# A change to a kernel

A Trainium2 kernel in raw Bass. Each change is traced through the code before it is run; then its result is given, and at the end why.

## The inputs

From the reference program:

~~~python
kernel_name = 'mk_xattn_seq_d4_seqx_r8_0d7540'
~~~

The reference program's inputs, by name, type and shape:

~~~text
x: float32 [8, 128, 128]
ctx_1024: float32 [8, 128, 128]
mask_BxS2_ff1: float32 [8, 128]
L0_xattn_wq: float32 [128, 128]
L0_xattn_wk: float32 [128, 128]
L0_xattn_wv: float32 [128, 128]
L0_xattn_wo: float32 [128, 128]
L0_xattn_bo: float32 [128]
L0_xattn_ln_gamma: float32 [128]
L0_xattn_ln_beta: float32 [128]
L1_xattn_wq: float32 [128, 1024]
L1_xattn_wk: float32 [128, 1024]
L1_xattn_wv: float32 [128, 1024]
L1_xattn_wo: float32 [1024, 128]
L1_xattn_norm_w: float32 [128]
L2_xattn_qkv_w: float32 [384, 128]
L2_xattn_sa_out_w: float32 [128, 128]
L2_xattn_sa_out_b: float32 [128]
L2_xattn_r_w1: float32 [128, 128]
L2_xattn_r_b1: float32 [128]
L2_xattn_r_w2: float32 [1, 128]
L2_xattn_r_b2: float32 [1]
L2_xattn_ca_in_w: float32 [384, 128]
L2_xattn_ca_in_b: float32 [384]
L2_xattn_ca_out_w: float32 [128, 128]
L2_xattn_ca_out_b: float32 [128]
L2_xattn_ff_w1: float32 [512, 128]
L2_xattn_ff_b1: float32 [512]
L2_xattn_ff_w2: float32 [128, 512]
L2_xattn_ff_b2: float32 [128]
L2_xattn_n1_g: float32 [128]
L2_xattn_n1_b: float32 [128]
L2_xattn_n2_g: float32 [128]
L2_xattn_n2_b: float32 [128]
L2_xattn_n3_g: float32 [128]
L2_xattn_n3_b: float32 [128]
L3_xattn_Wq: float32 [16, 128, 8]
L3_xattn_bq: float32 [16, 8]
L3_xattn_Wk: float32 [16, 128, 8]
L3_xattn_bk: float32 [16, 8]
L3_xattn_Wv: float32 [16, 128, 8]
L3_xattn_bv: float32 [16, 8]
L3_xattn_Wo: float32 [128, 128]
L3_xattn_bo: float32 [128]
L3_xattn_gamma: float32 [128]
L3_xattn_beta: float32 [128]
~~~

## The kernel

This version passes the check below. Parts that the changes do not touch are left out, as marked.

~~~python
from contextlib import ExitStack
import numpy as np
import concourse.bass as bass
from concourse import mybir
P = 128
B = 8
T = B * P
HALF = T // 2
H = 16
E = 8
HD = 64
NT = H * HD // P
FF = 512
BLOCK = 64
# ... lines 15 to 19 left out
AX = mybir.AxisListType
# ... lines 21 to 31 left out
WIDTH = {"a1": 2 * H * HD, "v1": H * HD, "o1": H * HD, "f1": FF, "f2": FF}
# ... lines 33 to 41 left out
def build(nc, xt_d, x_d, ctxt_d, mask_d, wmat_d, wcol_d, wrow_d, out_d):
    ctx = ExitStack()
    with ctx:
        def sb(name, shape, dt=F32):
            return ctx.enter_context(nc.sbuf_tensor(name, shape, dt))
        sems = {}
        def sem(name):
            if name not in sems:
                sems[name] = ctx.enter_context(nc.semaphore(name))
            return sems[name]
        wmat = sb("wmat", [P, N_MAT])
        wcol = sb("wcol", [P, len(COLS)])
        wrow = sb("wrow", [P, len(ROWS) * P])
        x = sb("x", [P, B, P])
        resid = sb("resid", [P, B, P])
        xn = sb("xn", [P, B, P])
        xnT = sb("xnT", [P, T])
        ctxT = sb("ctxT", [P, T])
        pad = xn[:, :, :].rearrange("p b t -> p (b t)")
        stackA = sb("stackA", [P, H * T], BF16)
        stackB = sb("stackB", [P, H * T], BF16)
        region = sb("region", [P, 8832])
        parts = sb("parts", [P, 6, T], BF16)
        rest = sb("rest", [P, 4, HALF])
        probs = sb("probs", [P, 2, T])
        vall = sb("vall", [P, B, P])
        vpad = sb("vpad", [P, 2, 4, SLOT])
        opad = sb("opad", [P, SLOT])
        onorm = sb("onorm", [P, 2, P])
        rsum = sb("rsum", [P, 2, P])
        maxs = sb("maxs", [P, 2, H])
        mres = sb("mres", [P, 2, 2, H])
        mparts = sb("mparts", [P, 2, 3, H], BF16)
        mrow = sb("mrow", [3 * H, 2, P], BF16)
        stats6 = sb("stats6", [P, B, 6])
        stats = sb("stats", [P, B, 2])
        rstd = sb("rstd", [P, B])
        half_ = sb("half_", [P, B])
# ... lines 80 to 86 stand in the diff
        zeros = sb("zeros", [P, T], BF16)
        ones = sb("ones", [P, T], BF16)
        rows = sb("rows", [H, 3, T], BF16)
        stackC = region[:, 0:8192].bitcast(BF16)
        psum = ctx.enter_context(nc.psum_tensor("psum", [P, 8, 512], F32))
        def bank(n, k=1):
            return psum[:, n, :] if k == 1 else psum[:, n:n + k, :].rearrange("p a n -> p (a n)")
        def mat(name):
            return wmat[:, MAT_AT[name][0]:MAT_AT[name][1]]
# ... lines 96 to 98 left out
        def row(name, n=1):
            i = ROWS.index(name)
            return wrow[:, i * P:(i + 1) * P].unsqueeze(1).broadcast_to([P, n, P])
        def tok(ap):
            return ap.rearrange("p (b t) -> p b t", t=P)
        class Layer:
# ... lines 105 to 110 left out
            PER = dict(q_mm=2, k_mm=2, v_mm=2, q_p0=2, q_p1=2, q_p2=2, k_p0=2, k_p1=2, k_p2=2, q_rest=2,
                       k_rest=2, q_stacked0=96, q_stacked1=96, k_stacked0=96, k_stacked1=96, smax_mm=2 * B,
                       max_done=2 * B, msplit=4 * B, mparts=B, mT_mm=B, mT_read=B, mrow_in0=8 * B, mrow_in1=8 * B,
                       s_mm=2 * B, exp_done=2 * B, pv_mm=2 * B, vpad_in=B, v_out=2, rsum=B, onorm=B,
                       z_mm=B, z_read=B, q_kept=0, k_kept=0, rows_done=0)
            def sem(self, what):
                return sem(what)
            def past(self, what):
                return ["L0", "L2", "LC", "L3"].index(self.n) * self.PER[what]
        L0 = Layer("L0", "q0", "k0", "v0", "o0", E ** -0.5, stackB, pad, ctxT, padded=True)
        L2 = Layer("L2", "q2", "k2", "v2", "o2", P ** -0.5, stackB, xnT, xnT, self_attn=True)
        LC = Layer("LC", "qc", "kc", "vc", "oc", E ** -0.5, stackC, ctxT, ctxT, "bq_c", "bk_c", "bv_c")
        L3 = Layer("L3", "q3", "k3", "v3", "o3", E ** -0.5, stackB, ctxT, ctxT, "bq_3", "bk_3", "bv_3")
        def heads(e):
            return [(s, 2 * e + s // 4, s % 4) for s in range(8)]
        def pe_kv(e, L):
            for g in range(2):
                mm = e.matmul(bank(2 + g), mat(L.k), L.k_in[:, g * HALF:(g + 1) * HALF], start=True, stop=True)
                mm.then_inc(L.sem("k_mm"), 1)
            for g in range(2):
                for b in range(4):
                    at = (4 * g + b) * P
                    mm = e.matmul(bank(4 + g)[:, b * P:(b + 1) * P], L.v_in[:, at:at + P], mat(L.v),
                                  start=True, stop=True)
                mm.then_inc(L.sem("v_mm"), 1)
# ... lines 136 to 143 left out
        def act_split(e, L, which):
            name = "qk"[which]
            bias = L.bk if which else L.bq
            for g in range(2):
                e.wait_ge(L.sem(f"{name}_mm"), L.past(f"{name}_mm") + g + 1)
                if L.self_attn:
                    e.wait_ge(L.sem(f"{name}_kept"), L.past(f"{name}_kept") + g + 1)
                    src = masked(which, g)
                else:
                    src = bank((2 if which else 6) + g)
                e.activation(parts[:, 3 * which, g * HALF:(g + 1) * HALF], src, ACT.Identity,
                             bias=col(bias) if bias else 0.0).then_inc(L.sem(f"{name}_p0"), 1)
        def masked(which, g):
            return probs[:, which, g * HALF:(g + 1) * HALF]
        def dve_split(e, L, which):
            name = "qk"[which]
            bias = L.bk if which else L.bq
            for g in range(2):
                if L.self_attn:
# ... lines 163 to 168 left out
                    src = masked(which, g)
                else:
                    src = bank((2 if which else 6) + g)
# ... lines 172 to 176 left out
        def pool_split(e, L, which):
            name = "qk"[which]
            for g in range(2):
                e.wait_ge(L.sem(f"{name}_rest"), L.past(f"{name}_rest") + g + 1)
                at = slice(g * HALF, (g + 1) * HALF)
# ... lines 182 to 186 left out
        def sync_stack(e, L, which, g):
# ... lines 188 to 190 left out
            at = slice(g * HALF, (g + 1) * HALF)
# ... lines 192 to 198 left out
        def pe_scores_max(e, L, b):
# ... lines 200 to 204 left out
                e.wait_ge(L.sem("v_out"), L.past("v_out") + 2)
# ... lines 206 to 212 left out
            for half in range(2):
                if b >= 1:
                    e.wait_ge(L.sem("max_done"), L.past("max_done") + 2 * b + half - 1)
                for s, i, j in heads(half):
                    at = (4 * i + j) * T + b * P
                    first = not L.self_attn or s % 4 == 0
                    mm = e.matmul(bank(2 * half, 2)[:, s * P:(s + 1) * P], stackA[:, at:at + P],
                                  L.kstack[:, at:at + P], start=(s % 4 == 0 or not L.self_attn),
                                  stop=not L.self_attn, skip_group_check=True)
                    if L.self_attn and s % 4 == 3:
                        mm = e.matmul(bank(2 * half + s // 4), identB[:, :], causal[:, 0, :],
                                      start=False, stop=True, skip_group_check=True)
                mm.then_inc(L.sem("smax_mm"), 1)
        def pe_max_rows(e, L, b):
            e.wait_ge(L.sem("mparts"), L.past("mparts") + b + 1)
            if b >= 3:
                e.wait_ge(L.sem("z_read"), L.past("z_read") + b - 2)
            t = bank(6 + (b + 1) % 2)[0:3 * H, 384:384 + P // 2].bitcast(BF16)
            e.transpose(t, mparts[:, b % 2, :, :].rearrange("p a h -> p (a h)"), identB[:, :])\
             .then_inc(L.sem("mT_mm"), 1)
        def pe_scores(e, L, b, half):
# ... lines 234 to 236 left out
                e.wait_ge(L.sem("exp_done"), L.past("exp_done") + 2 * b + half)
            for s, i, j in heads(half):
                at = (4 * i + j) * T + b * P
                mm = e.matmul(bank(4, 2)[:, s * P:(s + 1) * P], L.kstack[:, at:at + P],
                              stackA[:, at:at + P], start=(s % 4 == 0 or not L.self_attn),
                              stop=not L.self_attn, skip_group_check=True)
                if L.self_attn and s % 4 == 3:
                    mm = e.matmul(bank(4 + s // 4), identB[:, :], causal[:, 1, :],
                                  start=False, stop=True, skip_group_check=True)
            mm.then_inc(L.sem("s_mm"), 1)
        def pe_out(e, L, b, half):
            e.wait_ge(L.sem("exp_done"), L.past("exp_done") + 2 * b + half + 1)
# ... lines 249 to 252 left out
                    e.wait_ge(L.sem("z_read"), L.past("z_read") + b - 1)
                e.wait_ge(L.sem("mT_read"), L.past("mT_read") + min(b + 2, B))
# ... lines 255 to 259 left out
            for n, (s, i, j) in enumerate(heads(half)):
                pt = probs[:, half, s * P:(s + 1) * P]
                rows_ = slice(32 * j, 32 * j + 32)
                mm = e.matmul(o[rows_, P:2 * P], opad[:, 32 * i:32 * i + 32], pt,
                              start=False, stop=(i == 3), skip_group_check=True)
            mm.then_inc(L.sem("pv_mm"), 1)
# ... lines 266 to 268 left out
                     start=True, stop=True).then_inc(L.sem("z_mm"), 1)
# ... lines 270 to 284 left out
        def act_max_rows(e, L, b):
            e.wait_ge(L.sem("mT_mm"), L.past("mT_mm") + b + 1)
            if b >= 2:
                e.wait_ge(L.sem(f"mrow_in{b % 2}"), L.past(f"mrow_in{b % 2}") + 16 * (b // 2))
            t = bank(6 + (b + 1) % 2)[0:3 * H, 384:384 + P // 2].bitcast(BF16)
            e.copy(mrow[:, b % 2, :], t).then_inc(L.sem("mT_read"), 1)
        def act_exp(e, L, b, half):
            e.wait_ge(L.sem("s_mm"), L.past("s_mm") + 2 * b + half + 1)
            if b >= 1:
                e.wait_ge(L.sem("pv_mm"), L.past("pv_mm") + 2 * b + half - 1)
            e.activation(probs[:, half, :], bank(4, 2), ACT.Exp, scale=L.scale)\
             .then_inc(L.sem("exp_done"), 1)
# ... lines 297 to 303 left out
        def sync_attn(e, L):
            for b in range(B):
                e.wait_ge(L.sem("mT_read"), L.past("mT_read") + b + 1)
                e.dma_start(stack_rows(stackA, ROW_MAX, 3)[:, :, b * P:(b + 1) * P], mrow[:, b % 2, :])\
                 .then_inc(L.sem(f"mrow_in{b % 2}"), 16)
        def pool_v(e, L, b):
            if True:
                e.wait_ge(L.sem("v_out"), L.past("v_out") + b // 4 + 1)
                if b >= 2:
                    e.wait_ge(L.sem("pv_mm"), L.past("pv_mm") + 2 * b - 2)
# ... lines 314 to 316 left out
        def pool_attn(e, L):
            for b in range(B + 2):
                if b < B:
                    pool_split_max(e, L.sem("msplit"), L.past("msplit"), L.sem("max_done"), L.past("max_done"),
                                   L.sem("mT_mm"), L.past("mT_mm"), L.sem("mparts"), b)
                if b >= 2:
                    pool_v(e, L, b - 2)
        def dve_max(e, L, b):
            w = b % 2
            for half in range(2):
                e.wait_ge(L.sem("smax_mm"), L.past("smax_mm") + 2 * b + half + 1)
# ... lines 328 to 334 stand in the diff
            e.wait_ge(L.sem("pv_mm"), L.past("pv_mm") + 2 * b + 2)
            e.reciprocal(rsum[:, b % 2, :], o[:, P:2 * P]).then_inc(L.sem("rsum"), 1)
            e.wait_ge(L.sem("rsum"), L.past("rsum") + b + 1)
            if b >= 2:
                e.wait_ge(L.sem("z_mm"), L.past("z_mm") + b - 1)
            e.tensor_tensor(onorm[:, b % 2, :], o[:, 0:P], rsum[:, b % 2, :], ALU.mult)\
             .then_inc(L.sem("onorm"), 1)
        def dve_z(e, L, b):
            e.wait_ge(L.sem("z_mm"), L.past("z_mm") + b + 1)
            e.wait_ge(sem(f"resid_{L.n}"), 1)
            e.tensor_tensor(x[:, b, :], bank(6 + b % 2)[:, 2 * P:3 * P], resid[:, b, :], ALU.add)\
             .then_inc(L.sem("z_read"), 1)
            dve_stats(e, L.n, b, L.sem("z_read"), L.past("z_read"))
        def dve_stats(e, n, b, ready, past=0):
            e.wait_ge(ready, past + b + 1)
            e.bn_stats(stats6[:, b, :], x[:, b, :]).then_inc(sem(f"bn_{n}"), 1)
            e.wait_ge(sem(f"bn_{n}"), b + 1)
            e.bn_aggr(stats[:, b, :], stats6[:, b, :]).then_inc(sem(f"stats_{n}"), 1)
# ... lines 353 to 359 left out
        def dve_v(e, L):
            for g in range(2):
                e.wait_ge(L.sem("v_mm"), L.past("v_mm") + g + 1)
                out, src = vall[:, 4 * g:4 * g + 4, :], tok(bank(4 + g))
                if L.bv:
                    e.tensor_tensor(out, src, row(L.bv, 4), ALU.add).then_inc(L.sem("v_out"), 1)
                else:
                    e.tensor_copy(out, src).then_inc(L.sem("v_out"), 1)
        def pool_resid(e, n, bias, ready=None):
            if ready:
                e.wait_ge(sem(ready[0]), ready[1])
            e.tensor_tensor(resid[:, :, :], x[:, :, :], row(bias, B), ALU.add).then_inc(sem(f"resid_{n}"), 1)
        def pool_rstd(e, n, src, kind, eps):
            e.wait_ge(sem(f"stats_{src}"), B)
# ... lines 374 to 378 left out
            e.tensor_scalar(rstd[:, :], var, eps, None, ALU.add).then_inc(sem(f"rs_{n}"), 1)
            e.wait_ge(sem(f"rs_{n}"), 1)
            e.tensor_tensor(rstd[:, :], rstd[:, :], small[:, 0:1].broadcast_to([P, B]), ALU.pow)\
             .then_inc(sem(f"rs_{n}"), 1)
        def dve_xn(e, n, src, kind):
            if kind == "plain":
                return
            if kind == "rms":
                e.wait_ge(sem(f"stats_{src}"), B)
                e.tensor_tensor(half_[:, :], stats[:, :, 0], stats[:, :, 0], ALU.mult).then_inc(sem(f"msq_{n}"), 1)
                e.wait_ge(sem(f"msq_{n}"), 1)
                e.tensor_tensor(half_[:, :], half_[:, :], stats[:, :, 1], ALU.add).then_inc(sem(f"msq_{n}"), 1)
            e.wait_ge(sem(f"rs_{n}"), 2)
            for b in range(B):
                if kind == "rms":
                    e.tensor_scalar(xn[:, b, :], x[:, b, :], rstd[:, b:b + 1], None, ALU.mult)\
                     .then_inc(sem(f"xn_{n}"), 1)
                else:
                    e.tensor_scalar(xn[:, b, :], x[:, b, :], stats[:, b, 0:1], rstd[:, b:b + 1],
                                    ALU.subtract, ALU.mult).then_inc(sem(f"xn_{n}"), 1)
        def pe_turn(e, n, kind):
            from_ = x if kind == "plain" else xn
            for g in range(2):
                for b in range(4):
                    if kind != "plain":
                        e.wait_ge(sem(f"xn_{n}"), 4 * g + b + 1)
                    mm = e.transpose(bank(g)[:, b * P:(b + 1) * P], from_[:, 4 * g + b, :], identF[:, :])
                mm.then_inc(sem(f"turn_{n}"), 1)
        def act_turn(e, n, gain=None, bias=None):
            for g in range(2):
                e.wait_ge(sem(f"turn_{n}"), g + 1)
# ... lines 410 to 427 stand in the diff
            for g in range(NT // 4):
                if g >= 1:
                    e.wait_ge(sem("a_out"), g)
                for t in range(4):
# ... lines 432 to 438 stand in the diff
            for g in range(NT // 4):
# ... lines 440 to 727 stand in the diff
            for n in range(8):
                c, g = n // 2, n % 2
                if n >= 4:
                    e.wait_ge(sem("h_out"), n - 3)
                e.matmul(bank(2 + n % 4), mat("f1")[:, c * P:(c + 1) * P], xnT[:, g * HALF:(g + 1) * HALF],
                         start=True, stop=True).then_inc(sem("h_mm"), 1)
            e.wait_ge(sem("h_out"), 8)
            for b in range(B):
                if b >= 2:
                    e.wait_ge(sem("ff_read"), b - 1)
                for c in range(4):
                    mm = e.matmul(bank(b % 2)[:, 0:P], hT[:, c, b * P:(b + 1) * P], mat("f2")[:, c * P:(c + 1) * P],
                                  start=(c == 0), stop=(c == 3))
                mm.then_inc(sem("ff_mm"), 1)
        def act_ff(e):
            for n in range(8):
                c, g = n // 2, n % 2
                e.wait_ge(sem("h_mm"), n + 1)
                e.activation(hT[:, c, g * HALF:(g + 1) * HALF], bank(2 + n % 4), ACT.Relu, bias=col(f"f_b{c}"))\
                 .then_inc(sem("h_out"), 1)
        def dve_ff(e):
            for b in range(B):
                e.wait_ge(sem("ff_mm"), b + 1)
                e.wait_ge(sem("resid_FF"), 1)
                e.tensor_tensor(x[:, b, :], bank(b % 2)[:, 0:P], resid[:, b, :], ALU.add).then_inc(sem("ff_read"), 1)
        L0.extra = [("filled", 16 * 20), ("padrows", 48)]
# ... lines 754 to 756 left out
        def fill(e, stack, r, n, src, done):
            for k in range(0, n, E):
                m = min(E, n - k)
                e.dma_start(stack_rows(stack, r + k, m), src[0:m * H, :]).then_inc(done, 16)
        def put_row(e, stack, r, n, src, done):
            e.dma_start(stack_rows(stack, r, n), src).then_inc(done, 16)
        block = ctx.enter_context(nc.Block())
        @block.sync
        def _(e):
            c0 = MAT_AT["q2"][0]
            e.dma_start(xnT[:, :], xt_d).then_inc(sem("in_xT"), 16)
            e.dma_start(wmat[:, 0:c0], wmat_d[:, 0:c0]).then_inc(sem("in_w0"), 16)
            e.dma_start(ctxT[:, :], ctxt_d).then_inc(sem("in_ctx"), 16)
# ... lines 770 to 774 left out
            e.wait_ge(sem("consts"), 4)
            fill(e, stackA, ROW_ZERO, 16, zeros, sem("filled"))
            fill(e, stackB, ROW_ZERO, 48, zeros, sem("filled"))
            fill(e, stackA, ROW_KEY, 32, ones, sem("filled"))
            fill(e, stackB, ROW_MAX, 32, ones, sem("filled"))
            fill(e, stackA, ROW_MAX, 32, zeros, sem("filled"))
            for g in range(2):
                sync_stack(e, L0, 1, g)
                sync_stack(e, L0, 0, g)
            e.wait_ge(sem("padsplit"), 5)
            e.wait_ge(sem("filled"), 16 * 20)
# ... lines 786 to 793 stand in the diff
            fill(e, stackA, ROW_ZERO, 16, zeros, sem("filledA2"))
            fill(e, stackA, ROW_MAX, 32, zeros, sem("filledA2"))
            fill(e, stackA, ROW_KEY, 32, ones, sem("filledA2b"))
            e.wait_ge(sem("filledB2"), 160)
            e.wait_ge(sem("filledA2"), 96)
            e.wait_ge(sem("filledA2b"), 64)
            e.wait_ge(L2.sem("rows_done"), L2.past("rows_done") + 1)
            put_row(e, stackA, ROW_BLOCK, 1, rows[:, 0, :], sem("blockrows"))
            put_row(e, stackA, ROW_KEY, 1, rows[:, 1, :], sem("blockrows"))
            put_row(e, stackB, ROW_KEY, 1, rows[:, 2, :], sem("blockrows"))
# ... lines 804 to 806 left out
            fill(e, stackC, ROW_ZERO, 48, zeros, sem("filledC"))
            fill(e, stackC, ROW_MAX, 32, ones, sem("filledC"))
            sync_attn(e, L2)
            e.wait_ge(L2.sem("z_read"), L2.past("z_read") + B)
            put_row(e, stackA, ROW_MAX, 4, zeros[0:4 * H, :], sem("clearedQC"))
# ... lines 812 to 816 left out
            e.wait_ge(LC.sem("z_read"), LC.past("z_read") + B)
            put_row(e, stackB, ROW_KEY, 1, zeros[0:H, :], sem("clearedK3"))
# ... lines 819 to 821 left out
            fill(e, stackA, ROW_ZERO, 16 + 32, zeros, sem("clearedQ3"))
            fill(e, stackA, ROW_MAX, 32, zeros, sem("clearedQ3"))
# ... lines 824 to 831 left out
        def _(e):
            c = sem("consts")
            e.memset(zeros[:, :], 0.0).then_inc(c, 1)
            e.memset(ones[:, :], 1.0).then_inc(c, 1)
            p = sem("pre")
            e.memset(identF[:, :], 0.0).then_inc(p, 1)
            e.memset(identB[:, :], 0.0).then_inc(p, 1)
            e.wait_ge(p, 2)
            for m in (identF, identB):
                e.affine_select(out=m[:, :], in_=m[:, :], compare_op=ALU.not_equal, fill=1.0,
                                base=0, pattern=[[-1, P]], channel_multiplier=1).then_inc(c, 1)
            e.memset(vpad[:, :, :, :], 0.0).then_inc(p, 1)
            e.memset(opad[:, :], 0.0).then_inc(p, 1)
            e.memset(small[:, 0:1], -0.5).then_inc(p, 1)
# ... lines 846 to 856 stand in the diff
            e.affine_select(out=cz[:, 1], in_=cz[:, 1], compare_op=ALU.is_ge, fill=CAUSAL,
                            base=0, pattern=[[0, 4], [1, P]], channel_multiplier=-1).then_inc(c, 1)
            pool_split(e, L0, 1)
            pool_split(e, L0, 0)
            e.wait_ge(sem("in_x"), 16)
            e.wait_ge(sem("in_rows"), 16)
            pool_resid(e, "L0", "bo_0")
# ... lines 864 to 871 stand in the diff
            pool_split(e, L2, 0)
            pool_attn(e, L2)
            pool_rstd(e, "TC", "L2", "ln", 1e-5)
            pool_resid(e, "LC", "bo_c")
            pool_split(e, LC, 1)
            pool_split(e, LC, 0)
# ... lines 878 to 885 left out
            pool_rstd(e, "N3", "L3", "ln", 1e-5)
        @block.tensor
        def _(e):
            e.wait_ge(sem("in_w0"), 16)
            e.wait_ge(sem("in_xT"), 16)
            pe_q(e, L0, xnT)
# ... lines 892 to 908 stand in the diff
            e.wait_ge(sem("router"), 2)
            e.matmul(bank(0)[:, 0:2], mat("r1"), small[:, 4:6], start=True, stop=True).then_inc(sem("r_mm"), 1)
            e.wait_ge(sem("r_hidden"), 2)
            e.matmul(bank(1)[:, 0:2], rest[:, 0, 0:P], small[:, 6:8], start=True, stop=True).then_inc(sem("r_mm"), 1)
            pe_q(e, L2, xnT)
            pe_attn(e, L2)
            e.wait_ge(L2.sem("z_read"), L2.past("z_read") + B)
# ... lines 916 to 918 left out
            pe_q(e, LC, xnT)
            pe_attn(e, LC)
            e.wait_ge(LC.sem("z_read"), LC.past("z_read") + B)
# ... lines 922 to 926 left out
            e.wait_ge(sem("xnT_T3"), 2)
            pe_q(e, L3, xnT)
            pe_attn(e, L3)
        @block.scalar
        def _(e):
            e.wait_ge(sem("in_cols"), 16)
# ... lines 933 to 939 stand in the diff
            e.wait_ge(sem("r_mm"), 1)
            e.activation(small[:, 6:8], bank(0)[:, 0:2], ACT.Relu, bias=col("r_b1")).then_inc(sem("r_hidden"), 1)
            act_split(e, L2, 1)
            act_split(e, L2, 0)
            act_attn(e, L2)
            act_split(e, LC, 1)
# ... lines 946 to 955 left out
        def _(e):
            e.wait_ge(sem("in_mask"), 16)
            ps = sem("padsplit")
            u = rest[0:H, 0:2, :].rearrange("p a n -> p (a n)")
            v = rest[0:H, 2:4, :].rearrange("p a n -> p (a n)")
            e.tensor_scalar(u, pad[0:H, :], -1.0, -PAD / L0.scale, ALU.add, ALU.mult).then_inc(ps, 1)
# ... lines 962 to 964 left out
            e.tensor_tensor(v, u, rows[:, 0, :], ALU.subtract).then_inc(ps, 1)
# ... lines 966 to 968 left out
            e.tensor_tensor(rows[:, 2, :], v, rows[:, 1, :], ALU.subtract).then_inc(ps, 1)
            e.wait_ge(ps, 5)
            e.wait_ge(sem("in_ctx"), 16)
            e.tensor_tensor(pad[:, :], ctxT[:, :], pad[:, :], ALU.mult).then_inc(sem("padmul"), 1)
            e.wait_ge(sem("in_cols"), 16)
            dve_split(e, L0, 0)
            dve_split(e, L0, 1)
            dve_v(e, L0)
            dve_attn(e, L0)
            dve_xn(e, "N0", "L0", "ln")
            e.wait_ge(sem("xn_N0"), B)
            e.tensor_tensor(xn[:, :, :], xn[:, :, :], row("g_0", B), ALU.mult).then_inc(sem("aff"), 1)
            e.wait_ge(sem("aff"), 1)
            e.tensor_tensor(x[:, :, :], xn[:, :, :], row("b_0", B), ALU.add).then_inc(sem("aff"), 1)
# ... lines 983 to 1004 left out
            for n in range(3):
                ins = e.tensor_copy(rows[:, n, :].rearrange("p (b c t) -> p b c t", c=2, t=BLOCK),
# ... lines 1007 to 1029 left out
def kernel(**inputs):
# ... lines 1031 to 1036 left out
    l2, ca = a["L2_xattn_qkv_w"], a["L2_xattn_ca_in_w"]
# ... lines 1038 to 1088 left out
~~~

## The check

Each version is built for the chip and then run in the instruction-level simulator with its race detector on. The run must end, and the outputs must be finite and agree with the reference within bounds. A version can fail by a data race, a semaphore race, a deadlock, NaN or inf, wrong values, a read of memory that it has not written, or a refusal by the build. The simulator fills memory that was never written with NaN and refuses most reads of bytes that still belong to an earlier tile.

## Change 1, to the kernel above

~~~diff
--- before.py
+++ after.py
@@ -80,7 +80,6 @@
         small = sb("small", [P, 8])
         keep = sb("keep", [P, 2])
         keepn = sb("keepn", [P, 3, 2])
-        spad = sb("spad", [P, 4, 32])
         identF = sb("identF", [P, P])
         identB = sb("identB", [P, P], BF16)
         causal = sb("causal", [P, 2, HALF], BF16)
@@ -328,7 +327,7 @@
                 if b >= 2 and half == 0:
                     e.wait_ge(L.sem("mparts"), L.past("mparts") + b - 1)
                 e.tensor_reduce(maxs[:, w, 8 * half:8 * half + 8],
-                                bank(2 * half, 2).rearrange("p (h k) -> p h k", k=P), AX.X, ALU.max)\
+                                bank(2 * half, 2).rearrange("p (h k) -> p h k", k=P), AX.X, ALU.max, negate=True)\
                  .then_inc(L.sem("max_done"), 1)
         def dve_norm(e, L, b):
             o = bank(6 + b % 2)
@@ -410,18 +409,12 @@
                 e.activation(xnT[:, g * HALF:(g + 1) * HALF], bank(g), ACT.Identity,
                              scale=col(gain) if gain else 1.0, bias=col(bias) if bias else 0.0)\
                  .then_inc(sem(f"xnT_{n}"), 1)
-        f32A = stackA[:, :].bitcast(F32)
-        f32B = stackB[:, :].bitcast(F32)
-        t32 = f32A.rearrange("p (w h q) -> p w h q", w=2, h=H)
-        tb = stackB[:, :].rearrange("p (w a h q) -> p w a h q", w=2, a=2, h=H)
-        v1 = region[:, 0:4096].rearrange("p (b n) -> p b n", b=4)
-        on1 = region[:, 4096:6144].rearrange("p (w t q) -> p w t q", w=2, q=P)
-        mr1 = region[:, 6144:8192].bitcast(BF16).rearrange("p (w n) -> p w n", w=2)
-        cp1 = region[:, 8192:8704].rearrange("p (w q) -> p w q", w=2)
-        cb = parts[:, 0:2, :]
-        sel1 = rest[:, 0, :].bitcast(BF16).rearrange("p (t n) -> p t n", n=P)
-        rec3 = rest[:, 1, 0:3 * P // 2].bitcast(BF16).rearrange("p (a q) -> p a q", a=3)
-        o1s = rest[:, 2:4, :]
+        u32 = stackA[:, :].bitcast(F32).rearrange("p (w h k) -> p w h k", w=2, h=H)
+        v1 = region[:, 0:B * H * HD].rearrange("p (b n) -> p b n", b=B)
+        pT = rest[:, :, :].rearrange("p (a c) n -> p a (c n)", a=2)
+        pf = parts[:, :, :].rearrange("p a n -> p (a n)").bitcast(F32)
+        on1 = pf[:, 0:2 * NT * P].rearrange("p (t q) -> p t q", t=NT)
+        z1 = pf[:, 2 * NT * P:2 * NT * P + 2 * P]
         a1 = mat("a1").rearrange("p (h n) -> p h n", n=P)
         L1 = lambda what: sem(f"{what}_L1")
         def pe_a1(e):
@@ -432,7 +425,7 @@
                     for h in range(2):
                         r = slice(HD * h, HD * h + HD)
                         at = 2 * (4 * g + t)
-                        mm = e.matmul(bank(h)[:, t * P:(t + 1) * P], a1[r, at, :], a1[r, at + 1, :],
+                        mm = e.matmul(bank(h)[:, t * P:(t + 1) * P], a1[r, at + 1, :], a1[r, at, :],
                                       start=True, stop=True)
                 mm.then_inc(sem("a_mm"), 1)
         def act_a1(e):
@@ -440,288 +433,199 @@
                 e.wait_ge(sem("a_mm"), g + 1)
                 e.copy(a1[:, 8 * g:8 * g + 8, :].rearrange("p (t h) n -> p h t n", h=2),
                        psum[:, 0:2, :].rearrange("p h (t n) -> p h t n", n=P)).then_inc(sem("a_out"), 1)
-        def pe_t1(e, i):
-            for g in range(NT):
-                if g < 2 and i >= 2:
-                    e.wait_ge(L1("on"), 2 * (2 * i - 3) + g + 1)
-                if g == 1 and i >= 1:
-                    e.wait_ge(L1("mT_read"), 2 * i - 1)
-                    if i >= 2:
-                        e.wait_ge(L1("z_read"), 2 * i - 3)
-                if g == 0 and i == 1:
-                    e.wait_ge(L1("v_out"), 4)
-                if i * NT + g >= 2:
-                    e.wait_ge(L1("t_out"), 2 * (i * NT + g - 1))
-                for h in range(2):
-                    mm = e.matmul(bank(2 + g % 2)[:, 2 * h * P:2 * (h + 1) * P], a1[:, 2 * g + h, :],
-                                  xnT[:, 2 * i * P:2 * (i + 1) * P], start=True, stop=True)
-                mm.then_inc(L1("t_mm"), 1)
-        def act_t1(e, i):
-            for g in range(NT):
-                e.wait_ge(L1("t_mm"), i * NT + g + 1)
-                src = bank(2 + g % 2).rearrange("p (h q) -> p h q", h=2)
-                e.copy(t32[:, i % 2, 2 * g:2 * g + 2, :], src).then_inc(L1("t_out"), 1)
-                e.copy(tb[:, i % 2, 0, 2 * g:2 * g + 2, :], src).then_inc(L1("t_out"), 1)
-        def dve_t1(e, i):
-            for g in range(NT):
-                e.wait_ge(L1("t_out"), 2 * (i * NT + g + 1))
-                e.tensor_tensor(tb[:, i % 2, 1, 2 * g:2 * g + 2, :], t32[:, i % 2, 2 * g:2 * g + 2, :],
-                                tb[:, i % 2, 0, 2 * g:2 * g + 2, :], ALU.subtract).then_inc(L1("t_rest"), 1)
-        def pe_v1(e, i):
-            e.wait_ge(L1("staged"), i + 1)
-            for n in range(4):
-                bb, g = n // 2, n % 2
-                if i >= 1:
-                    if n < 2:
-                        e.wait_ge(L1("on"), 2 * (2 * i - 2) + n + 1)
-                        e.wait_ge(L1("t_out"), 2 * NT * (i + 1))
-                    if n == 1:
-                        e.wait_ge(L1("mT_read"), 2 * i)
-                        e.wait_ge(L1("z_read"), 2 * i - 2) if i >= 2 else None
-                elif n < 2:
-                    e.wait_ge(L1("t_out"), 2 * NT)
+        def pe_v1(e):
+            e.wait_ge(sem("a_out"), NT // 4)
+            for n in range(2 * B):
                 if n >= 2:
-                    e.wait_ge(L1("v_out"), 4 * i + n - 1)
-                e.matmul(bank(2 + n % 2), cp1[:, i % 2, bb * P:(bb + 1) * P], mat("v1")[:, g * 512:(g + 1) * 512],
-                         start=True, stop=True).then_inc(L1("v_mm"), 1)
-        def act_v1(e, i):
-            for n in range(4):
-                e.wait_ge(L1("v_mm"), 4 * i + n + 1)
-                e.copy(v1[:, 2 * (i % 2) + n // 2, (n % 2) * 512:(n % 2 + 1) * 512], bank(2 + n % 2))\
-                 .then_inc(L1("v_out"), 1)
-        def pe_max1(e, b, half):
-            i, bb = b // 2, b % 2
-            e.wait_ge(L1("t_rest"), i * NT + 4 * half + 4)
-            if 2 * b + half >= 1:
-                e.wait_ge(L1("max_done"), 2 * b + half)
-            for s in range(8):
-                h = 8 * half + s
-                for n, (ta, ca) in enumerate(((0, 0), (0, 1), (1, 0))):
-                    mm = e.matmul(bank(0, 2)[:, s * P:(s + 1) * P], tb[:, i % 2, ta, h, bb * P:(bb + 1) * P],
-                                  cb[:, ca, b * P:(b + 1) * P], start=(n == 0), stop=(n == 2))
-            mm.then_inc(L1("smax_mm"), 1)
-        def pe_maxrow1(e, b):
-            e.wait_ge(L1("mparts"), b + 1)
-            i = b // 2
-            if b == 0:
-                e.wait_ge(L1("v_out"), 4)
-            elif b % 2:
-                e.wait_ge(L1("t_out"), 2 * NT * min(i + 2, B // 2))
-            else:
-                e.wait_ge(L1("v_out"), 4 * min(i + 1, B // 2))
-            if b >= 2:
-                e.wait_ge(L1("on"), 2 * (b - 1))
-            e.transpose(bank(3)[0:3 * H, 0:P // 2].bitcast(BF16),
-                        mparts[:, b % 2, :, :].rearrange("p a h -> p (a h)"), identB[:, :])\
-             .then_inc(L1("mT_mm"), 1)
+                    e.wait_ge(L1("v_out"), n - 1)
+                e.matmul(bank(n % 2), ctxT[:, n // 2 * P:(n // 2 + 1) * P],
+                         mat("v1")[:, n % 2 * 512:(n % 2 + 1) * 512], start=True, stop=True)\
+                 .then_inc(L1("v_mm"), 1)
+        def act_v1(e):
+            for n in range(2 * B):
+                e.wait_ge(L1("v_mm"), n + 1)
+                e.copy(v1[:, n // 2, n % 2 * 512:(n % 2 + 1) * 512], bank(n % 2)).then_inc(L1("v_out"), 1)
+        def pe_u1(e, i, g):
+            if i * NT + g >= 1:
+                e.wait_ge(L1("u_out"), i * NT + g)
+            for h in range(2):
+                mm = e.matmul(bank(7)[:, 2 * h * P:2 * (h + 1) * P], a1[:, 2 * g + h, :],
+                              ctxT[:, 2 * i * P:2 * (i + 1) * P], start=True, stop=True)
+            mm.then_inc(L1("u_mm"), 1)
+        def act_u1(e, i, g):
+            e.wait_ge(L1("u_mm"), i * NT + g + 1)
+            e.copy(u32[:, i % 2, 2 * g:2 * g + 2, :], bank(7).rearrange("p (h k) -> p h k", h=2))\
+             .then_inc(L1("u_out"), 1)
+        def chunks(b):
+            if b // 2 + 1 >= B // 2:
+                return [(), (), (), ()]
+            return [(4 * (b % 2) + n,) for n in range(4)]
         def pe_s1(e, b, half):
             i, bb = b // 2, b % 2
-            if half == 0:
-                e.wait_ge(L1(f"mrow_in{b % 2}"), 16 * (b // 2 + 1))
+            e.wait_ge(L1("u_out"), i * NT + 4 * half + 4)
+            if b >= 1:
+                e.wait_ge(L1("exp_done"), 2 * b + half - 1)
+            for g in range(2):
+                h0 = 8 * half + 4 * g
+                mm = e.matmul(bank(2 * half + g), xnT[:, b * P:(b + 1) * P],
+                              u32[:, i % 2, h0:h0 + 4, bb * P:(bb + 1) * P], start=True, stop=True)
+            mm.then_inc(L1("s_mm"), 1)
+        def pe_turn1(e, b, half):
+            e.wait_ge(L1("norm"), 2 * b + half + 1)
             if 2 * b + half >= 1:
-                e.wait_ge(L1("exp_done"), 2 * b + half)
-            for g in range(2):
-                h0 = 8 * half + 4 * g
-                e.matmul(bank(4 + g), ones[:, 0:P], mr1[:, b % 2, h0 * P:(h0 + 4) * P],
-                         start=True, stop=False)
-                mm = e.matmul(bank(4 + g), cp1[:, i % 2, bb * P:(bb + 1) * P],
-                              t32[:, i % 2, h0:h0 + 4, bb * P:(bb + 1) * P], start=False, stop=True)
-            mm.then_inc(L1("s_mm"), 1)
+                e.wait_ge(L1("pT_out"), 2 * b + half)
+            for s in range(8):
+                mm = e.transpose(bank(4, 2)[:, s * P:(s + 1) * P], probs[:, half, s * P:(s + 1) * P], identF[:, :])
+            mm.then_inc(L1("turn_mm"), 1)
         def pe_out1(e, b, half):
-            e.wait_ge(L1("exp_done"), 2 * b + half + 1)
-            e.wait_ge(L1("v_out"), 4 * (b // 2 + 1))
-            if b >= 1:
-                e.wait_ge(L1("o_out"), 2 * b + half - 1)
+            e.wait_ge(L1("pT_out"), 2 * b + half + 1)
+            if 2 * b + half >= 1:
+                e.wait_ge(L1("o_out"), 2 * b + half)
+            if b >= 2 and b % 2 == 0 and half == 0:
+                e.wait_ge(L1("z_read"), b // 2)
             for s in range(8):
                 t, pp, h = s // 2, s % 2, 8 * half + s
-                mm = e.matmul(bank(6 + half)[HD * pp:HD * pp + HD, t * P:(t + 1) * P],
-                              v1[:, b % 4, h * HD:(h + 1) * HD], probs[:, half, s * P:(s + 1) * P],
+                mm = e.matmul(bank(6)[HD * pp:HD * pp + HD, t * P:(t + 1) * P],
+                              v1[:, b, h * HD:(h + 1) * HD], pT[:, half, s * P:(s + 1) * P],
                               start=True, stop=True)
             mm.then_inc(L1("pv_mm"), 1)
-        def pe_sums1(e, b):
-            if b % 2 == 0 and b // 2 + 1 < B // 2:
-                e.wait_ge(L1("t_out"), 2 * NT * (b // 2 + 2))
-            elif b // 2 + 1 < B // 2:
-                e.wait_ge(L1("v_out"), 4 * (b // 2 + 2))
-            elif b >= 1:
-                e.wait_ge(L1("on"), 2 * b)
-            for i in range(4):
-                for j in range(4):
-                    h = 4 * j + i
-                    mm = e.matmul(bank(2)[32 * j:32 * j + 32, 0:P], spad[:, i, :],
-                                  probs[:, h // 8, (h % 8) * P:(h % 8 + 1) * P],
-                                  start=(i == 0), stop=(i == 3))
-            mm.then_inc(L1("sum_mm"), 1)
-        def pe_spread1(e, b):
-            e.wait_ge(L1("rec3"), 3 * (b + 1))
-            if b >= 1:
-                e.wait_ge(L1("z_read"), b)
-            for half in range(2):
-                for t in range(4):
-                    for n in range(3):
-                        mm = e.matmul(bank(2 + half)[:, t * P:(t + 1) * P], sel1[:, 4 * half + t, :],
-                                      rec3[:, n, :], start=(n == 0), stop=(n == 2))
-                mm.then_inc(L1("spread_mm"), 1)
-        def pe_z1(e, b):
-            e.wait_ge(L1("on"), 2 * b + 2)
-            e.wait_ge(L1("mT_read"), min(b + 3, B))
-            if b == B - 1:
-                pass
+        def pe_z1(e, i):
+            e.wait_ge(L1("o_out"), 4 * (i + 1))
             for t in range(NT):
-                mm = e.matmul(bank(3)[:, 0:P], on1[:, b % 2, t, :], mat("o1")[:, t * P:(t + 1) * P],
+                mm = e.matmul(bank(6)[:, 0:2 * P], mat("o1")[:, t * P:(t + 1) * P], on1[:, t, :],
                               start=(t == 0), stop=(t == NT - 1))
             mm.then_inc(L1("z_mm"), 1)
+        def pe_zturn1(e, i):
+            e.wait_ge(L1("z_out"), i + 1)
+            for bb in range(2):
+                mm = e.transpose(bank(6)[:, (2 + bb) * P:(3 + bb) * P], z1[:, bb * P:(bb + 1) * P], identF[:, :])
+            mm.then_inc(L1("zt_mm"), 1)
         def pe_l1(e):
-            pe_t1(e, 0)
-            pe_v1(e, 0)
-            pe_max1(e, 0, 0)
-            pe_max1(e, 0, 1)
-            pe_maxrow1(e, 0)
+            pe_s1(e, 0, 0)
+            pe_s1(e, 0, 1)
+            for b in range(B):
+                c = chunks(b)
+                if b + 1 < B:
+                    pe_s1(e, b + 1, 0)
+                if b >= 2 and b % 2 == 0:
+                    pe_z1(e, b // 2 - 1)
+                for g in c[0]:
+                    pe_u1(e, b // 2 + 1, g)
+                if b >= 2 and b % 2 == 0:
+                    pe_zturn1(e, b // 2 - 1)
+                pe_turn1(e, b, 0)
+                for g in c[1]:
+                    pe_u1(e, b // 2 + 1, g)
+                pe_out1(e, b, 0)
+                for g in c[2]:
+                    pe_u1(e, b // 2 + 1, g)
+                pe_turn1(e, b, 1)
+                for g in c[3]:
+                    pe_u1(e, b // 2 + 1, g)
+                if b + 1 < B:
+                    pe_s1(e, b + 1, 1)
+                pe_out1(e, b, 1)
+            pe_z1(e, B // 2 - 1)
+            pe_zturn1(e, B // 2 - 1)
+        def act_exp1(e, b, half):
+            e.wait_ge(L1("max_done"), 2 * b + half + 1)
+            if b >= 1:
+                e.wait_ge(L1("turn_mm"), 2 * b + half - 1)
+            for s in range(8):
+                ins = e.activation(probs[:, half, s * P:(s + 1) * P], bank(2 * half, 2)[:, s * P:(s + 1) * P],
+                                   ACT.Exp, bias=maxs[:, b % 2, 8 * half + s:8 * half + s + 1])
+            ins.then_inc(L1("exp_done"), 1)
+        def act_pT1(e, b, half):
+            e.wait_ge(L1("turn_mm"), 2 * b + half + 1)
+            if b >= 1:
+                e.wait_ge(L1("pv_mm"), 2 * b + half - 1)
+            e.copy(pT[:, half, :], bank(4, 2)).then_inc(L1("pT_out"), 1)
+        def act_out1(e, b, half):
+            e.wait_ge(L1("pv_mm"), 2 * b + half + 1)
+            if b >= 2 and b % 2 == 0:
+                e.wait_ge(L1("z_mm"), b // 2)
+            bb = b % 2
+            e.copy(on1[:, 4 * half:4 * half + 4, bb * P:(bb + 1) * P], bank(6).rearrange("p (t q) -> p t q", q=P))\
+             .then_inc(L1("o_out"), 1)
+        def act_z1(e, i):
+            e.wait_ge(L1("z_mm"), i + 1)
+            if i >= 1:
+                e.wait_ge(L1("zt_mm"), i)
+            e.copy(z1, bank(6)[:, 0:2 * P]).then_inc(L1("z_out"), 1)
+        def act_l1(e):
+            act_exp1(e, 0, 0)
+            act_exp1(e, 0, 1)
+            for b in range(B):
+                c = chunks(b)
+                if b >= 2 and b % 2 == 0:
+                    act_z1(e, b // 2 - 1)
+                for g in c[0]:
+                    act_u1(e, b // 2 + 1, g)
+                act_pT1(e, b, 0)
+                for g in c[1]:
+                    act_u1(e, b // 2 + 1, g)
+                if b + 1 < B:
+                    act_exp1(e, b + 1, 0)
+                act_out1(e, b, 0)
+                for g in c[2]:
+                    act_u1(e, b // 2 + 1, g)
+                act_pT1(e, b, 1)
+                for g in c[3]:
+                    act_u1(e, b // 2 + 1, g)
+                act_out1(e, b, 1)
+                if b + 1 < B:
+                    act_exp1(e, b + 1, 1)
+            act_z1(e, B // 2 - 1)
+        def dve_max1(e, b, half):
+            e.wait_ge(L1("s_mm"), 2 * b + half + 1)
+            e.tensor_reduce(maxs[:, b % 2, 8 * half:8 * half + 8],
+                            bank(2 * half, 2).rearrange("p (h k) -> p h k", k=P), AX.X, ALU.max, negate=True)\
+             .then_inc(L1("max_done"), 1)
+        def dve_norm1(e, b, half):
+            n = 2 * b + half + 1
+            p8 = probs[:, half, :].rearrange("p (h k) -> p h k", k=P)
+            sums = mres[:, half, 0, 0:8]
+            rec = mres[:, half, 1, 0:8]
+            e.wait_ge(L1("exp_done"), n)
+            e.tensor_reduce(sums, p8, AX.X, ALU.add).then_inc(L1("sum"), 1)
+            e.wait_ge(L1("sum"), n)
+            e.reciprocal(rec, sums).then_inc(L1("rec"), 1)
+            e.wait_ge(L1("rec"), n)
+            e.tensor_tensor(p8, p8, rec.unsqueeze(2).broadcast_to([P, 8, P]), ALU.mult).then_inc(L1("norm"), 1)
+        def dve_z1(e, i):
+            e.wait_ge(L1("zt_mm"), i + 1)
+            xs = x[:, 2 * i:2 * i + 2, :]
+            e.tensor_tensor(xs, tok(bank(6)[:, 2 * P:4 * P]), xs, ALU.add).then_inc(L1("z_read"), 1)
+            for b in (2 * i, 2 * i + 1):
+                dve_stats(e, "L1", b, L1("z_read"), i - b)
+        def dve_l1(e):
+            dve_max1(e, 0, 0)
+            dve_max1(e, 0, 1)
+            dve_norm1(e, 0, 0)
             for b in range(B):
                 if b + 1 < B:
-                    pe_max1(e, b + 1, 0)
-                pe_s1(e, b, 0)
+                    dve_max1(e, b + 1, 0)
+                dve_norm1(e, b, 1)
+                if b >= 2 and b % 2 == 0:
+                    dve_z1(e, b // 2 - 1)
                 if b + 1 < B:
-                    pe_max1(e, b + 1, 1)
-                if b >= 1:
-                    pe_spread1(e, b - 1)
-                pe_out1(e, b, 0)
-                pe_s1(e, b, 1)
-                if b // 2 + 1 < B // 2:
-                    (pe_v1 if b % 2 else pe_t1)(e, b // 2 + 1)
-                pe_out1(e, b, 1)
-                if b + 1 < B:
-                    pe_maxrow1(e, b + 1)
-                pe_sums1(e, b)
-                if b >= 1:
-                    pe_z1(e, b - 1)
-            pe_spread1(e, B - 1)
-            pe_z1(e, B - 1)
-        def act_maxrow1(e, b):
-            e.wait_ge(L1("mT_mm"), b + 1)
-            if b >= 2:
-                e.wait_ge(L1(f"mrow_in{b % 2}"), 16 * (b // 2))
-            e.copy(mrow[:, b % 2, :], bank(3)[0:3 * H, 0:P // 2].bitcast(BF16)).then_inc(L1("mT_read"), 1)
-        def act_exp1(e, b, half):
-            e.wait_ge(L1("s_mm"), 2 * b + half + 1)
-            if b >= 1:
-                e.wait_ge(L1("sum_mm"), b)
-            e.activation(probs[:, half, :], bank(4, 2), ACT.Exp).then_inc(L1("exp_done"), 1)
-        def act_out1(e, b, half):
-            e.wait_ge(L1("pv_mm"), 2 * b + half + 1)
-            if b >= 1:
-                e.wait_ge(L1("on"), 2 * b + half - 1)
-            e.copy(o1s[:, half, :], bank(6 + half)).then_inc(L1("o_out"), 1)
-        def act_l1(e):
-            for g in range(2):
-                e.copy(cb[:, 0, g * HALF:(g + 1) * HALF], ctxT[:, g * HALF:(g + 1) * HALF]).then_inc(L1("c_part"), 1)
-            act_t1(e, 0)
-            act_v1(e, 0)
-            act_maxrow1(e, 0)
-            for b in range(B):
-                act_exp1(e, b, 0)
-                act_out1(e, b, 0)
-                act_exp1(e, b, 1)
-                if b // 2 + 1 < B // 2:
-                    (act_v1 if b % 2 else act_t1)(e, b // 2 + 1)
-                act_out1(e, b, 1)
-                if b + 1 < B:
-                    act_maxrow1(e, b + 1)
-        def dve_max1(e, b, half):
-            e.wait_ge(L1("smax_mm"), 2 * b + half + 1)
-            if b >= 2 and half == 0:
-                e.wait_ge(L1("mparts"), b - 1)
-            e.tensor_reduce(maxs[:, b % 2, 8 * half:8 * half + 8],
-                            bank(0, 2).rearrange("p (h k) -> p h k", k=P), AX.X, ALU.max)\
-             .then_inc(L1("max_done"), 1)
-        def dve_rec1(e, b):
-            e.wait_ge(L1("sum_mm"), b + 1)
-            r = L1("rec3")
-            e.reciprocal(rsum[:, 0, :], bank(2)[:, 0:P]).then_inc(L1("rec"), 1)
-            e.wait_ge(L1("rec"), 2 * b + 1)
-            if b >= 1:
-                e.wait_ge(L1("spread_mm"), 2 * b)
-            e.tensor_copy(rec3[:, 0, :], rsum[:, 0, :]).then_inc(r, 1)
-            e.wait_ge(r, 3 * b + 1)
-            e.tensor_tensor(rsum[:, 1, :], rsum[:, 0, :], rec3[:, 0, :], ALU.subtract).then_inc(L1("rec"), 1)
-            e.wait_ge(L1("rec"), 2 * b + 2)
-            e.tensor_copy(rec3[:, 1, :], rsum[:, 1, :]).then_inc(r, 1)
-            e.wait_ge(r, 3 * b + 2)
-            e.tensor_tensor(rec3[:, 2, :], rsum[:, 1, :], rec3[:, 1, :], ALU.subtract).then_inc(r, 1)
-        def dve_on1(e, b):
-            for half in range(2):
-                e.wait_ge(L1("spread_mm"), 2 * b + half + 1)
-                e.wait_ge(L1("o_out"), 2 * b + half + 1)
-                if b >= 2:
-                    e.wait_ge(L1("z_mm"), b - 1)
-                e.tensor_tensor(on1[:, b % 2, 4 * half:4 * half + 4, :].rearrange("p t q -> p (t q)"),
-                                bank(2 + half), o1s[:, half, :], ALU.mult).then_inc(L1("on"), 1)
-        def dve_z1(e, b):
-            e.wait_ge(L1("z_mm"), b + 1)
-            e.tensor_tensor(x[:, b, :], bank(3)[:, 0:P], x[:, b, :], ALU.add).then_inc(L1("z_read"), 1)
-            dve_stats(e, "L1", b, L1("z_read"))
-        def dve_l1(e):
-            e.wait_ge(L1("c_part"), 2)
-            e.tensor_tensor(cb[:, 1, :], ctxT[:, :], cb[:, 0, :], ALU.subtract).then_inc(L1("c_rest"), 1)
-            dve_t1(e, 0)
-            dve_max1(e, 0, 0)
-            dve_max1(e, 0, 1)
-            for b in range(B):
-                if b >= 1:
-                    dve_rec1(e, b - 1)
-                if b >= 2:
-                    dve_z1(e, b - 2)
-                if b + 1 < B:
-                    dve_max1(e, b + 1, 0)
+                    dve_norm1(e, b + 1, 0)
                     dve_max1(e, b + 1, 1)
-                if b >= 1:
-                    dve_on1(e, b - 1)
-                if b % 2 == 0 and b // 2 + 1 < B // 2:
-                    dve_t1(e, b // 2 + 1)
-            dve_rec1(e, B - 1)
-            dve_z1(e, B - 2)
-            dve_on1(e, B - 1)
-            dve_z1(e, B - 1)
+            dve_z1(e, B // 2 - 1)
         def pool_split_max(e, chain, chain0, max_done, max0, read, read0, done, b):
             w = b % 2
             e.wait_ge(max_done, max0 + 2 * b + 2)
             if b >= 2:
                 e.wait_ge(read, read0 + b - 1)
-            e.tensor_scalar(mparts[:, w, 0, :], maxs[:, w, :], -1.0, None, ALU.mult).then_inc(chain, 1)
+            e.tensor_copy(mparts[:, w, 0, :], maxs[:, w, :]).then_inc(chain, 1)
             e.wait_ge(chain, chain0 + 4 * b + 1)
-            e.tensor_tensor(mres[:, w, 0, :], maxs[:, w, :], mparts[:, w, 0, :], ALU.add).then_inc(chain, 1)
+            e.tensor_tensor(mres[:, w, 0, :], maxs[:, w, :], mparts[:, w, 0, :], ALU.subtract).then_inc(chain, 1)
             e.wait_ge(chain, chain0 + 4 * b + 2)
-            e.tensor_scalar(mparts[:, w, 1, :], mres[:, w, 0, :], -1.0, None, ALU.mult).then_inc(chain, 1)
+            e.tensor_copy(mparts[:, w, 1, :], mres[:, w, 0, :]).then_inc(chain, 1)
             e.wait_ge(chain, chain0 + 4 * b + 3)
-            e.tensor_tensor(mres[:, w, 1, :], mres[:, w, 0, :], mparts[:, w, 1, :], ALU.add).then_inc(chain, 1)
+            e.tensor_tensor(mres[:, w, 1, :], mres[:, w, 0, :], mparts[:, w, 1, :], ALU.subtract).then_inc(chain, 1)
             e.wait_ge(chain, chain0 + 4 * b + 4)
-            e.tensor_scalar(mparts[:, w, 2, :], mres[:, w, 1, :], -1.0, None, ALU.mult).then_inc(done, 1)
-        def sync_l1(e):
-            for b in range(B):
-                e.wait_ge(L1("mT_read"), b + 1)
-                if b >= 2:
-                    e.wait_ge(L1("s_mm"), 2 * b - 2)
-                e.dma_start(mr1[0:3, b % 2, :].rearrange("d (h t) -> d h t", h=H), mrow[:, b % 2, :])\
-                 .then_inc(L1(f"mrow_in{b % 2}"), 16)
-        def pool_stage1(e, i):
-            if i >= 2:
-                e.wait_ge(L1("s_mm"), 4 * (i - 1))
-            e.tensor_copy(cp1[:, i % 2, :], ctxT[:, 2 * i * P:2 * (i + 1) * P]).then_inc(L1("staged"), 1)
-        def pool_l1(e):
-            e.memset(region[:, 6144:8192], 0.0).then_inc(L1("zero"), 1)
-            e.memset(sel1, 0.0).then_inc(L1("sel"), 1)
-            pool_stage1(e, 0)
-            e.wait_ge(L1("sel"), 1)
-            sv = sel1.rearrange("p (j k) (h d) -> p (j k) h d", k=2, h=2)
-            for j in range(4):
-                e.affine_select(out=sv[:, 2 * j:2 * j + 2], in_=sv[:, 2 * j:2 * j + 2], compare_op=ALU.not_equal,
-                                fill=1.0, base=-32 * j, pattern=[[-2, 2], [-1, 2], [0, HD]],
-                                channel_multiplier=1).then_inc(L1("zero"), 1)
-            pool_stage1(e, 1)
-            for b in range(B):
-                pool_split_max(e, L1("msplit"), 0, L1("max_done"), 0, L1("mT_mm"), 0, L1("mparts"), b)
-                if b % 2 and b // 2 + 2 < B // 2:
-                    pool_stage1(e, b // 2 + 2)
+            e.tensor_copy(mparts[:, w, 2, :], mres[:, w, 1, :]).then_inc(done, 1)
         hT = stackA[:, 0:8192].bitcast(F32).rearrange("p (c t) -> p c t", t=T)
         def pe_ff(e):
             e.wait_ge(sem("xnT_TF"), 2)
@@ -786,8 +690,7 @@
             for n in range(3):
                 put_row(e, stackB, ROW_KEY + n, 1, rows[:, n, :], sem("padrows"))
             sync_attn(e, L0)
-            sync_l1(e)
-            e.wait_ge(L1("smax_mm"), 2 * B)
+            e.wait_ge(L0.sem("z_read"), L0.past("z_read") + B)
             fill(e, stackB, ROW_ZERO, 48, zeros, sem("filledB2"))
             fill(e, stackB, ROW_MAX, 32, ones, sem("filledB2"))
             e.wait_ge(L1("s_mm"), 2 * B)
@@ -846,11 +749,6 @@
             e.memset(causal[:, :, :], 0.0).then_inc(p, 1)
             e.wait_ge(p, 6)
             e.memset(opad[:, :].rearrange("p (i c) -> p i c", c=40)[:, :, 0:E], 1.0).then_inc(c, 1)
-            e.memset(spad[:, :, :], 0.0).then_inc(p, 1)
-            e.wait_ge(p, 7)
-            for i in range(4):
-                e.memset(spad[:, i, i:i + 1], 1.0).then_inc(c, 1)
-            e.memset(spad[:, 0, 4:32], 1.0).then_inc(c, 1)
             cz = causal[:, :, :].rearrange("p a (h k) -> p a h k", k=P)
             e.affine_select(out=cz[:, 0], in_=cz[:, 0], compare_op=ALU.is_ge, fill=CAUSAL,
                             base=0, pattern=[[0, 4], [-1, P]], channel_multiplier=1).then_inc(c, 1)
@@ -864,8 +762,6 @@
             pool_attn(e, L0)
             pool_rstd(e, "N0", "L0", "ln", 1e-5)
             pool_rstd(e, "T1", "X1", "rms", 1e-6)
-            e.wait_ge(sem("stats_L0"), B)
-            pool_l1(e)
             pool_rstd(e, "T2", "L1", "ln", 1e-5)
             pool_resid(e, "L2", "bo_2")
             pool_split(e, L2, 1)
@@ -892,17 +788,19 @@
             e.wait_ge(sem("padmul"), 1)
             e.wait_ge(sem("in_ctx"), 16)
             pe_kv(e, L0)
-            e.wait_ge(sem("consts"), 12)
+            e.wait_ge(sem("consts"), 7)
             e.wait_ge(sem("in_w"), 16)
             pe_a1(e)
-            e.wait_ge(sem("a_out"), NT // 4)
+            pe_v1(e)
+            e.wait_ge(L1("v_out"), 2 * B)
             pe_attn(e, L0)
             e.wait_ge(L0.sem("z_read"), L0.past("z_read") + B)
+            for g in range(NT):
+                pe_u1(e, 0, g)
             pe_turn(e, "T1", "rms")
             e.wait_ge(sem("xnT_T1"), 2)
-            e.wait_ge(L1("zero"), 5)
-            e.wait_ge(L1("c_rest"), 1)
             pe_l1(e)
+            e.wait_ge(L1("z_read"), B // 2)
             pe_turn(e, "T2", "ln")
             e.wait_ge(sem("xnT_T2"), 2)
             pe_kv(e, L2)
@@ -933,7 +831,10 @@
             act_split(e, L0, 0)
             act_split(e, L0, 1)
             act_a1(e)
+            act_v1(e)
             act_attn(e, L0)
+            for g in range(NT):
+                act_u1(e, 0, g)
             act_turn(e, "T1", "norm_w")
             act_l1(e)
             act_turn(e, "T2", "n1_g", "n1_b")
~~~

### Trace

1. Hunks in order.
 - `spad` is removed.
 - `dve_max` gains `negate=True`.
 - Views are replaced: `u32` on `stackA`, `v1` on `region`, `pT` on `rest`, `on1`/`z1` on `parts`.
 - `pe_a1` swaps its operands.
 - The L1 functions are rewritten: scores in banks 0-3, turns in 4-5, outputs and projection in 6, `u` in 7.
 - `pool_split_max` uses copies and subtracts; the stage, selector and max-row code goes.
 - Sync drops `sync_l1` and waits on L0 `z_read`.
 - Pool drops the `spad` memsets and `pool_l1`.
 - PE's `consts` count goes from 12 to 7; `pe_v1` and `pe_u1(0, g)` move earlier; a wait on `z_read_L1` is added.
 - ACT gains `act_v1` and `act_u1`.

2. Negated max. `maxs` now holds -m. The old chain made bf16(-m), then m + part, then negated again. The new chain makes bf16(-m), then `maxs - mparts`, then a copy. Both give three parts summing to -m. The chain increments stay at four plus `done`, matching `msplit=4 * B`. The meaning for L0, L2, LC and L3 is unchanged.

3. Views. `stackA` has 16384 bf16, so 8192 floats = 2·16·256. `v1` needs 8·1024 = 8192 of the 8832 in `region`. `pT` is 2·1024 floats, all of `rest`. `parts` has 6144 bf16 = 3072 floats; `on1` takes 0:2048 (t=8, q=256) and `z1` 2048:2304. All fit, and the SBUF total falls.

4. Algebra. Old a1 = XᵀY, t = a1ᵀ·xn, score = ctxᵀ·t. New a1 = YᵀX, u = a1ᵀ·ctx = XᵀY·ctx, score = xnᵀ·u, the same number laid out [q, k]. The bias -max is then per partition, as ACTIVATE's `func(scale * in + bias)` takes a [128,1] operand. `pe_turn1` makes [k, q]; `v1` as lhsT gives [d, q] at rows 64·pp for head 8·half+2t+pp. `pe_z1` gives [e, q] over t, and `pe_zturn1` turns it to [q, e]. Values agree.

5. `consts`. zeros, ones and two identity selects make 4; the `opad` ones memset 5; two causal selects 7. PE waits for 7. `p` reaches 6 before `wait_ge(p, 6)`. Both close.

6. Early `pe_v1`. Banks 0-1 were last read by `act_a1`, and `wait_ge(sem("a_out"), NT // 4)` = 2 closes that. n=2 waits for `v_out` 1, n=15 for 14, freeing the right bank. ACT runs `act_a1`, `act_v1`, `act_attn`; PE waits for 16 before `pe_attn`. `ctxT` is awaited through `in_ctx`. Can L0 clobber `region`? The printed alias is `stackC`, filled only after `rows_done`, on lines partly left out. No printed conflict.

7. `u`. PE reaches `pe_u1(e, 0, g)` after L0 `z_read` reaches 8, so bank 7 and `stackA` have no L0 reader left. ACT writes u32 slot 0 after `u_mm`. Trip b=0 makes i=1, g=0..3 and b=1 makes g=4..7. `pe_s1(2,0)` in trip 1 needs `u_out` 12, and `pe_s1(2,1)` needs 16, placed after chunk 3. Slot reuse: i=2, g=0 overwrites slot 0 in trip 2, behind `pe_s1(1,1)` issued in trip 0. The Trainium skill says matmuls start and complete in program order, so `u_mm` covers those reads. At b=6 `chunks` returns empty tuples.

8. Scores and `maxs`. `pe_s1(b,half)` waits for `exp_done` 2b+half-1, exactly exp(b-1,half), the last reader of its banks. `dve_max1(b)` overwrites `maxs[b%2]` after that `s_mm`, hence after exp(b-2). Only the last of eight ACTIVATEs increments `exp_done`; could the first seven be uncovered? The ScalarE queue is strict FIFO in the Trainium skill, with engine-attached updates on completion, so the last one's increment comes behind the others.

9. Normalise and turn. Order on DVE: norm(0,0); trip 0: max(1,0), norm(0,1), norm(1,0), max(1,1). `n=2b+half+1` matches each increment of `sum`, `rec` and `norm`, and each dependent DVE step has its own wait. exp(b+1,half) waits for `turn_mm` 2b+half+1, so `probs` is free. `pe_turn1` waits for all previous `pT_out`, freeing banks 4-5. `act_pT1` waits for `pv_mm` 2b+half-1, freeing that half of `pT`. `mres` was last used by Pool in L0, long behind its `z_read`.

10. Bank 6. `pe_out1` waits for `o_out` 2b+half. At b=2: z(0) waits for `o_out` 4; `act_z1` reads after `z_mm` 1; `pe_zturn1` waits for `z_out` 1; DVE reads after `zt_mm` 1; out(2,0) waits for `z_read` 1. Every writer follows the previous reader. `act_out1(2,0)` waits for `z_mm` 1 before reusing `on1`. `act_z1` reuses `z1` after `zt_mm` i. At the end z(3) waits for `o_out` 16 and T2 waits for `z_read` 4.

11. Deadlock, trip b=2. PE: s(3,0), z(0), u, zturn, turn(2,0), u, out(2,0), u, turn(2,1), u, s(3,1), out(2,1). ACT: z(0), u, pT(2,0), u, exp(3,0), out(2,0), u, pT(2,1), u, out(2,1), exp(3,1). DVE: max(3,0), norm(2,1), z(0), norm(3,0), max(3,1). norm(2,0), needed by turn(2,0), ran in trip 1. out(2,0) needs DVE z(0), which needs only exp(2,1) and zturn, both earlier. exp(3,0) needs max(3,0) and turn(2,0). max(3,1) needs s(3,1), which needs exp(2,1). exp(3,1) comes last. No cycle. Trip 7 omits the b+1 calls on all three queues alike.

12. `dve_z1` stats: `i - b + b + 1` = i+1, the count just raised; `bn_L1` and `stats_L1` still rise once per b, to 8. Pool's T2 wait on `stats_L1` holds.

13. Sync. `stackB` refill now needs only L0's readers, closed by `z_read` 8; L1 no longer touches it. `filledB2`: 6+4 DMAs = 160. `stackA` refill waits for `s_mm_L1` 16, behind every read of `u32`. `rest` and `parts` pass to L2 through `z_read_L1` on DVE and PE.

14. Removed names. `on`, `mT_read`, `smax_mm`, `t_out` and `spread_mm` of L1 appear in no printed wait after the change. Whether a left-out wait still counts `z_mm_L1` or `z_read_L1` to 8 cannot be seen.

15. Weighing. No printed line gives a race, cycle or wrong index. The riskiest new access is bank 6, shared by outputs, projection and its transpose; `wait_ge(L1("z_read"), b // 2)` in `pe_out1` closes it. The remaining risk is left-out waits and early use of `region`. The forecast is a pass.

Verdict before the run: it passes the check (chance of passing: 83 in 100).

### Result

The version passed the check.

## Why change 1 passed

A near version deadlocked:

~~~text
DeadlockException: Deadlock detected!
simulate(): machine quiescent with 30 timeline(s) still parked — deadlock:
  core 0 I-162: parked on SemWait { wait: SyncWait { sync_type: semaphore, id: 127, ant_name: Some("s_mm_L1"), wait_mode: sem_ge_imm, wait_value: Some(16), wait_reg: None }, receive_overhead_ns: 0 }
  core 0 I-1772: parked on SemWait { wait: SyncWait { sync_type: semaphore, id: 181, ant_name: Some("u_out_L1"), wait_mode: sem_ge_imm, wait_value: Some(12), wait_reg: None }, receive_overhead_ns: 12 }
[cut]
~~~

From that version to this one:

~~~diff
--- before.py
+++ after.py
@@ -460,5 +460,5 @@
             if b // 2 + 1 >= B // 2:
                 return [(), (), (), ()]
-            return [(3,), (4, 5), (6,), (7,)] if b % 2 else [(0,), (1,), (2,), ()]
+            return [(4 * (b % 2) + n,) for n in range(4)]
         def pe_s1(e, b, half):
             i, bb = b // 2, b % 2
~~~

The easiest place to break was the PE queue at the start of trip b=1. There `pe_s1(e, b + 1, 0)` is `pe_s1(2, 0)`, with i=1, and `e.wait_ge(L1("u_out"), i * NT + 4 * half + 4)` asks for 12. It stands before all four chunks of that trip, so groups 0 to 3 of i=1 must already be issued in trip 0. `[(4 * (b % 2) + n,) for n in range(4)]` does that: eight groups from the prologue plus four make 12. Groups 4 to 7 follow in trip 1, ahead of `pe_s1(2, 1)`, which asks for 16.

The near version issued only (0,), (1,), (2,) in trip 0, so `u_out` could reach 11. Group 3 stood behind the waiting score matmul on the same queue.

Its message shows I-1772 parked on `u_out_L1` at 12. The message names no call; `pe_u1(1, 4)` and `pe_s1(3, 0)` also ask for 12, but come later on the PE queue, so the wait is that of `pe_s1(2, 0)`. I-162, on `s_mm_L1` at 16, is likely Sync's refill wait, starved as a consequence.

The rule comes from the code: a queue must not wait for a count whose producing matmul it issues later.

The trace in hindsight. The forecast was right. Step 7 decided it: it sets `g=0..3` in trip 0 against the 12 that `pe_s1(2,0)` needs, though it does not write out 8 + 4 = 12. Step 11 traced trip 2, not trip 1, where the near version stopped.

One false step, harmless: step 11 says DVE z(0) "needs only exp(2,1) and zturn". It is also queued behind `dve_max1(3, 0)`, which waits for `s_mm` 7 from `pe_s1(3, 0)`; PE issues that first in trip 2, so no cycle follows.

Steps 6 and 14 rested on left-out lines, about early use of `region` and unseen waits on `z_mm_L1` or `z_read_L1`. The pass settles both for the simulator; a chip run was not run.

To carry over. When producer matmuls are spread in chunks over a software-pipelined loop, sum the chunks issued before each consumer's wait on the same queue, at the trip that first uses the next slot.
